# Stacked graph network on molecules: filter convolutions, layer norms, graph convolutions

A Trainium2 kernel in Tile, and a series of changes to it. Each change is traced through the code, then its result is given.

`sparse_stack` permutes each molecule's atoms, packs near edges into fixed slots in DRAM, and runs two filter layers with graph convolutions at the end; `dense_stack` runs only when `flag` is above zero. The main loop makes three chunks per pair of molecules: TensorE forms filters and gathers, ScalarE applies activations and copies gathers out of PSUM, and VectorE forms messages and slot sums. Work per group of up to four pairs lives in generators held in queues. `slot` gives one queue a turn, then gives one to the queue named in `owing`, whose `yield True` left a `ps_n` bank unread. Tile sets the semaphores and the pools' slot waits, and `in_order` adds dependencies between successive loop instructions of one engine.

## The inputs

The reference program's inputs, by name, type and shape:

~~~text
x: float32 [128, 64, 128]
adj: float32 [128, 64, 64]
L0_gnn_widths: float32 [20]
L0_gnn_offsets: float32 [20]
L0_gnn_w_in2f: float32 [128, 128]
L0_gnn_fw1: float32 [20, 128]
L0_gnn_fb1: float32 [128]
L0_gnn_fw2: float32 [128, 128]
L0_gnn_fb2: float32 [128]
L0_gnn_ow1: float32 [128, 128]
L0_gnn_ob1: float32 [128]
L0_gnn_ow2: float32 [128, 128]
L0_gnn_ob2: float32 [128]
L1_gnn_W1: float32 [128, 64]
L1_gnn_b1: float32 [128]
L1_gnn_W2: float32 [128, 128]
L1_gnn_b2: float32 [128]
L1_gnn_Wa: float32 [128, 128]
L1_gnn_Wd1: float32 [128, 128]
L1_gnn_bd1: float32 [128]
L1_gnn_Wd2: float32 [128, 128]
L1_gnn_bd2: float32 [128]
L2_gnn_W0: float32 [128, 128]
L2_gnn_b0: float32 [128]
L2_gnn_W1: float32 [128, 128]
L2_gnn_b1: float32 [128]
L2_gnn_W2: float32 [128, 128]
L2_gnn_b2: float32 [128]
L3_gnn_W: float32 [128, 128]
L3_gnn_b: float32 [128]
~~~

## The kernel

This version passes the check below. Parts that the changes do not touch are left out, as marked.

~~~python
from collections import deque
from contextlib import ExitStack, nullcontext
import numpy as np
import concourse.bass as bass
import concourse.tile as tile
from concourse import mybir
from concourse.masks import make_identity
from concourse._compat import with_exitstack
F32 = mybir.dt.float32
AF = mybir.ActivationFunctionType
ALU = mybir.AluOpType
AX = mybir.AxisListType
PSUM = bass.MemoryType.PSUM
DRAM = bass.MemoryType.DRAM
P = 128
A = 64
EDGES = A * A
C = 128
CUTOFF = 5.0
NG0 = 20
NG1 = 64
LN_EPS = 1e-5
GCN_EPS = 1e-6
MAGIC = 1.5 * 2.0**23
PI = float(np.pi)
TINY = float(np.finfo(np.float32).tiny)
# ... lines 27 to 30 left out
CAPS = ((30, 21, 18, 17, 16, 14, 13, 12), (33, 23, 21, 19, 18, 17, 16, 15))
SLOTS = tuple(sum(c) for c in CAPS)
BASES = tuple(tuple(sum(c[:r]) for r in range(8)) for c in CAPS)
GSLOTS = tuple(8 * n for n in SLOTS)
CHUNKS = tuple(n // 3 for n in GSLOTS)
ROUNDS = (5, 4, 4, 4, 4, 3, 3, 3)
FAR = -1e30
X_LIMIT = 40.0
def offsets1():
    spacing = np.float32(CUTOFF) / np.float32(NG1 - 1)
    return np.append(np.arange(NG1 - 1, dtype=np.float32) * spacing, np.float32(CUTOFF))
@with_exitstack
def dense_stack(ctx: ExitStack, tc: tile.TileContext, t: dict, out: bass.AP):
    nc = tc.nc
    x, adj = t["x"], t["adj"]
    NB = x.shape[0]
    NP = NB // 2
    GS = 4
    const = ctx.enter_context(tc.tile_pool(name="const", bufs=1))
    dram = ctx.enter_context(tc.tile_pool(name="scratch", bufs=1, space=DRAM))
    edge = ctx.enter_context(tc.tile_pool(name="edge", bufs=3))
    work = ctx.enter_context(tc.tile_pool(name="work", bufs=2))
    node = ctx.enter_context(tc.tile_pool(name="node", bufs=2))
    ps_x = ctx.enter_context(tc.tile_pool(name="ps_x", bufs=2, space=PSUM))
    ps_w = ctx.enter_context(tc.tile_pool(name="ps_w", bufs=2, space=PSUM))
    ps_n = ctx.enter_context(tc.tile_pool(name="ps_n", bufs=2, space=PSUM))
    def dram_ap(ap, offset, dims):
        return bass.AP(tensor=ap.tensor, offset=ap.offset + offset, ap=dims)
    def load_matrix(name, rows=C, queue=nc.scalar):
        w = const.tile([rows, C], F32, name=f"w_{name}")
        queue.dma_start(w, t[name])
        return w
    def load_column(name, queue=nc.scalar):
        b = const.tile([P, 1], F32, name=f"c_{name}")
        queue.dma_start(b, t[name].rearrange("(p o) -> p o", o=1))
        return b
    def load_row(name, times=1, queue=nc.scalar):
        b = const.tile([1, times * C], F32, name=f"r_{name}")
        queue.dma_start(b, dram_ap(t[name], 0, [[0, 1], [0, times], [1, C]]))
        return b
    def loads(n):
        layer, b = divmod(n, NB)
        groups = 4 if layer == 0 else 2
        span, rows = EDGES // groups, P // groups
        d = edge.tile([P, span], F32, tag="d", name=f"d_{n}")
        for g in range(groups):
            nc.sync.dma_start(
                d[g * rows : (g + 1) * rows, :],
                dram_ap(adj, b * EDGES + g * span, [[0, rows], [1, span]]),
            )
        w = edge.tile([P, EDGES], F32, tag="w", name=f"w_{n}")
        nc.sync.dma_start(w, dram_ap(weight_dram[layer], b * EDGES, [[0, P], [1, EDGES]]))
        return d, w
    ident = const.tile([P, P], F32, name="ident")
    make_identity(nc, ident)
    ones = const.tile([1, P], F32, name="ones")
    nc.vector.memset(ones, 1.0)
    neg_half = const.tile([P, NP], F32, name="neg_half")
    nc.gpsimd.memset(neg_half, -0.5)
    half_pi = const.tile([P, 1], F32, name="half_pi")
    nc.vector.memset(half_pi, PI / 2)
    x_all = const.tile([P, NP, C], F32, name="x_all")
# ... lines 93 to 95 left out
    rc_dram = dram.tile([NB, EDGES], F32, name="rc_dram")
    a2_dram = dram.tile([NB, EDGES], F32, name="a2_dram")
# ... lines 98 to 100 left out
    for q in range(4):
        cut = slice(q * 1024, (q + 1) * 1024)
        dd = work.tile([NB, 1024], F32, tag="a", name=f"rc_d{q}", bufs=3)
        nc.sync.dma_start(dd, adj_rows[:, cut])
        r = work.tile([NB, 1024], F32, tag="h", name=f"rc_r{q}")
# ... lines 106 to 111 left out
        rc = work.tile([NB, 1024], F32, tag="p", name=f"rc_{q}")
# ... lines 113 to 119 left out
    def act(*args, **kw):
        nonlocal n_act
        n_act += 1
        with tc.issue_after(table.ins) if n_act <= 400 else nullcontext():
            return nc.scalar.activation(*args, **kw)
    neg_off = [const.tile([P, 1], F32, name=f"neg_off{i}") for i in range(2)]
    coeff0 = const.tile([P, 1], F32, name="coeff0")
    width0 = const.tile([P, 1], F32, name="width0")
    fw1 = const.tile([P, 4, C], F32, name="fw1")
# ... lines 129 to 144 left out
    w1t = const.tile([P, 2, C], F32, name="w1t")
    nc.gpsimd.memset(w1t, 0.0)
    def filter_layer(layer):
# ... lines 148 to 173 left out
        p["nb1"] = const.tile([P, 1], F32, name=f"nb1_{layer}")
        nc.vector.tensor_scalar(p["nb1"], p["b1"], -1.0, None, ALU.mult)
        u = ps_n.tile([P, 512], F32, tag="n", name=f"shift_{layer}")
        nc.tensor.matmul(u[:, 0:1], lhsT=p["w2"], rhs=p["b1"], start=True, stop=True)
        p["b2s"] = const.tile([P, 1], F32, name=f"b2s_{layer}")
# ... lines 179 to 184 left out
    def late_constants():
# ... lines 186 to 193 left out
        a_all = g["a"] = const.tile([P, NP, A], F32, name="a_all")
# ... lines 195 to 198 left out
        eye = const.tile([P, A], F32, name="eye")
        nc.vector.tensor_add(eye, ident[:, 0:A], ident[:, A : 2 * A])
        deg = const.tile([P, NP], F32, name="deg")
# ... lines 202 to 206 left out
        g["dinv2"] = const.tile([P, NP], F32, name="dinv2")
        g["dinv3"] = const.tile([P, NP], F32, name="dinv3")
        some = const.tile([P, NP], F32, name="some")
# ... lines 210 to 216 left out
        for i in (2, 3):
            g[f"blk{i}"] = const.tile([P, GS, P], F32, name=f"blk{i}")
            nc.gpsimd.memset(g[f"blk{i}"], 0.0)
            yield
    def layernorm(y, dst, n, name):
        stats = node.tile([P, n, 6], F32, tag=f"st{n}", name=f"st_{name}")
        mv = node.tile([P, n, 2], F32, tag=f"mv{n}", name=f"mv_{name}")
# ... lines 224 to 227 left out
        rstd = node.tile([P, n], F32, tag=f"rs{n}", name=f"rs_{name}")
# ... lines 229 to 238 left out
    def node_before(layer, p):
        w = layers[layer]
        tp = ps_n.tile([P, 512], F32, tag="n", name=f"xT_{layer}_{p}")
        nc.tensor.transpose(tp[:, 0:P], x_all[:, p, :], ident)
        xt = node.tile([P, P], F32, tag="xt", name=f"xt_{layer}_{p}")
        nc.vector.tensor_copy(xt, tp[:, 0:P])
        yield
        yp = ps_n.tile([P, 512], F32, tag="n", name=f"yT_{layer}_{p}")
        nc.tensor.matmul(yp[:, 0:P], lhsT=w["win"], rhs=xt, start=True, stop=True)
        y = node.tile([P, P], F32, tag="y", name=f"y_{layer}_{p}", bufs=3)
# ... lines 249 to 251 left out
    def node_after(layer, p, agg):
        w = layers[layer]
        u = ps_n.tile([P, 512], F32, tag="n", name=f"u_{layer}_{p}")
        nc.tensor.matmul(
            u[:, 0:P], lhsT=w["o1"], rhs=agg.rearrange("f b i -> f (b i)"), start=True, stop=True
        )
        a = node.tile([P, P], F32, tag="na", name=f"na_{layer}_{p}")
        act(a, u[:, 0:P], AF.Abs, bias=w["c1"])
        h = node.tile([P, P], F32, tag="nh", name=f"nh_{layer}_{p}")
        nc.vector.tensor_scalar(h, u[:, 0:P], w["c1"], 0.0, ALU.add, ALU.max)
        yield
        act(a, a, AF.Exp, scale=-1.0)
        yield
        act(a, a, AF.Ln, scale=0.5, bias=half)
        yield
        nc.vector.tensor_add(h, h, a)
        yield
        o = ps_n.tile([P, 512], F32, tag="n", name=f"o_{layer}_{p}")
        nc.tensor.matmul(o[:, 0:P], lhsT=ones, rhs=w["c2"], start=True, stop=False)
        nc.tensor.matmul(o[:, 0:P], lhsT=h, rhs=w["o2"], start=False, stop=True)
        y = node.tile([P, 1, C], F32, tag="ny", name=f"ny_{layer}_{p}")
        nc.vector.tensor_add(y[:, 0, :], o[:, 0:P], x_all[:, p, :])
        yield
        yield from layernorm(y, x_all[:, p : p + 1, :], 1, f"{layer}_{p}")
    def elu(ps, bias, name, twice=False):
        m = node.tile([P, 512], F32, tag="em", name=f"em_{name}")
        r = node.tile([P, 512], F32, tag="er", name=f"er_{name}")
# ... lines 279 to 289 left out
    def graph_convs(k):
        pairs = slice(k * GS, (k + 1) * GS)
        xs = x_all[:, pairs, :]
        def bank(name):
            ps = ps_n.tile([P, 512], F32, tag="n", name=f"{name}_{k}")
            return ps, ps.rearrange("p (s c) -> p s c", s=GS)
        def normal(i):
# ... lines 297 to 307 left out
            nT = node.tile([P, GS, P], F32, tag=f"nT{i}", name=f"nT{i}_{k}")
# ... lines 309 to 311 left out
        def times(name, lhs, rhs):
            flat, ps = bank(name)
            for s in range(GS):
                nc.tensor.matmul(ps[:, s, :], lhsT=lhs(s), rhs=rhs(s), start=True, stop=True)
            y = node.tile([P, GS, P], F32, tag="gy", name=f"gy_{name}_{k}")
            nc.vector.tensor_copy(y, ps)
            return y
        def biased(name, bias, lhs, rhs):
            flat, ps = bank(name)
            nc.tensor.matmul(flat, lhsT=ones, rhs=bias, start=True, stop=False)
            for s in range(GS):
                nc.tensor.matmul(ps[:, s, :], lhsT=lhs(s), rhs=rhs(s), start=False, stop=s == GS - 1)
            return ps
# ... lines 325 to 328 left out
        xt = node.tile([P, 512], F32, tag="gxt", name=f"gxt_{k}")
# ... lines 330 to 343 left out
        z = node.tile([P, GS, C], F32, tag="gz", name=f"gz2_{k}")
# ... lines 345 to 351 left out
        z = node.tile([P, GS, C], F32, tag="gz", name=f"gz3_{k}")
# ... lines 353 to 358 left out
    half = const.tile([P, 1], F32, name="half")
    nc.vector.memset(half, 0.5)
    neg_one = const.tile([P, 1], F32, name="neg_one")
    nc.vector.memset(neg_one, -1.0)
    def gaussians(n, d):
        w = layers[n // NB]
        act(d, d, AF.Square, bias=w["off"])
        act(d, d, AF.Exp, scale=w["coeff"])
    def halves(layer, k, weights, agg):
        if layer == 0:
            q, h = 2 * (k // 2), k % 2
# ... lines 370 to 377 left out
    def weigh(n, k, y, weights):
        v = weights[:, k * 1024 : (k + 1) * 1024].rearrange("f (i j) -> f i j", j=A)
        o = (n % 2) * A
        nc.gpsimd.tensor_tensor(
            v, v, y[:, o : o + A].unsqueeze(1).to_broadcast([P, 16, A]), ALU.mult
        )
    def filter_in(c):
        w = c["w"]
        ps = ps_x.tile([P, 2, 512], F32, tag="x", name=f"px_{c['id']}")
        for j, (group, col) in enumerate(c["at"]):
            nc.tensor.matmul(
                ps[:, j, :], lhsT=w["w1"][:, group, :], rhs=c["d"][:, col : col + 512],
                start=True, stop=True,
            )
        a = work.tile([P, 2, 512], F32, tag="a", name=f"a_{c['id']}", bufs=3)
        act(a, ps, AF.Abs, bias=w["b1"])
        act(a, a, AF.Exp, scale=-1.0)
        act(a, a, AF.Ln, scale=0.5, bias=half)
        c["ps"], c["a"] = ps, a
    def hidden(c):
        c["h"] = work.tile([P, 2, 512], F32, tag="h", name=f"h_{c['id']}")
        nc.vector.scalar_tensor_tensor(c["h"], c["ps"], c["w"]["nb1"], c["a"], ALU.max, ALU.add)
    def filter_out(c):
        c["pw"] = []
        for j in range(2):
            pw = ps_w.tile([P, 512], F32, tag="w", name=f"pw_{c['id']}_{j}")
            nc.tensor.matmul(pw, lhsT=c["w"]["w2"], rhs=c["h"][:, j, :], start=True, stop=True)
            c["pw"].append(pw)
    def message(c):
        m = work.tile([P, 2, 512], F32, tag="p", name=f"m_{c['id']}")
        for j in range(2):
            nc.vector.scalar_tensor_tensor(
                m[:, j, :], c["pw"][j], c["w"]["b2s"], c["wv"][:, j, :], ALU.add, ALU.mult
            )
        c["m"] = m
    def collect(c):
        nc.vector.tensor_reduce(
            c["av"], c["m"].rearrange("f q (i j) -> f q i j", j=A), AX.X, ALU.add
        )
        if c["done"] is not None:
            background.append(c["done"])
    urgent, background = deque(), deque([late_constants()])
    def run(queue, n):
        while queue and n:
            try:
                next(queue[0])
                n -= 1
            except StopIteration:
                queue.popleft()
    N = 2 * NB
# ... lines 428 to 430 left out
    for k in range(4):
        weigh(0, k, feats[0, 0], loaded[0][1])
    def then(layer, p, agg):
        yield from node_after(layer, p, agg)
        if layer == 1 and p % GS == GS - 1:
            background.append(graph_convs(p // GS))
# ... lines 437 to 449 left out
    for n in range(N):
# ... lines 451 to 455 left out
        if b % 2 == 0:
            agg = node.tile([P, 2, A], F32, tag="agg", name=f"agg_{layer}_{p}")
# ... lines 458 to 477 left out
def sparse_stack(ctx: ExitStack, tc: tile.TileContext, t: dict, out: bass.AP, flag):
    nc = tc.nc
    x, adj = t["x"], t["adj"]
    NB = x.shape[0]
    NP = NB // 2
    GS = 4
    GROUPS = [[slice(GS * q, GS * (q + 1)) for q in range(NP // GS)]] * 2
    GROUPS[1] = GROUPS[1][:-1] + [slice(NP - 4, NP - 2), slice(NP - 2, NP - 1), slice(NP - 1, NP)]
    NS = NP // 8
    const = ctx.enter_context(tc.tile_pool(name="sconst", bufs=1))
    dram = ctx.enter_context(tc.tile_pool(name="sscratch", bufs=1, space=DRAM))
    edge = ctx.enter_context(tc.tile_pool(name="sedge", bufs=2))
    ps_n = ctx.enter_context(tc.tile_pool(name="sps_n", bufs=2, space=PSUM))
    places = [const.tile([NB, A], F32, name=f"place{i}") for i in range(2)]
    odd = const.tile([P, 5 + NS], F32, name="odd")
    nc.gpsimd.memset(odd, 0.0)
    with (
        tc.tile_pool(name="count", bufs=1) as pre,
        tc.tile_pool(name="count_ps", bufs=1, space=PSUM) as ps_pre,
    ):
        entries = pre.tile([NB, A, A], F32, name="entries")
        some = pre.tile([NB, A, A], BF16, name="some")
        near = pre.tile([NB, A, A], BF16, name="near")
# ... lines 501 to 505 left out
        def count(v, name):
            n = A
            while n > 2:
                n //= 2
                w = pre.tile([NB, A, n], BF16, tag=f"half{n}", name=f"{name}{n}")
                nc.vector.tensor_add(w, v[:, :, 0:n], v[:, :, n : 2 * n])
                v = w
            total = pre.tile([NB, A], F32, name=name)
            nc.vector.tensor_add(total, v[:, :, 0], v[:, :, 1])
            return total
        tie = pre.tile([NB, A], I32, name="tie")
        nc.gpsimd.iota(tie, pattern=[[-1, A]], base=A - 1, channel_multiplier=0)
        order = pre.tile([NB, A], F32, name="order")
        nc.vector.tensor_copy(order, tie)
        caps = pre.tile([NB, 2, 8], F32, name="caps")
        most = pre.tile([NB, 8], F32, name="most")
# ... lines 522 to 528 left out
        def rank(i, number):
            key = pre.tile([NB, A], F32, name=f"key{i}")
            nc.vector.scalar_tensor_tensor(key, number, float(A), order, ALU.mult, ALU.add)
            before = pre.tile([NB, A, A], BF16, tag="before", name=f"before{i}")
# ... lines 533 to 537 left out
            r_i = pre.tile([NB, A], I32, name=f"r_i{i}")
            nc.vector.tensor_copy(r_i, rank)
            p_i = pre.tile([NB, A], I32, name=f"p_i{i}")
# ... lines 541 to 546 left out
        def crowded(i, number):
            over = pre.tile([NB, 8, A], F32, tag="over", name=f"over{i}")
# ... lines 549 to 552 left out
            crowd = pre.tile([NB, 8], F32, name=f"crowd{i}")
# ... lines 554 to 560 left out
        below = pre.tile([NB, A * A], BF16, name="below")
# ... lines 562 to 566 left out
        ):
            w1 = pre.tile([k, C], F32, name=f"w1_{i}")
            nc.scalar.dma_start(w1, t[w])
            b1 = pre.tile([P, 1], F32, name=f"b1_{i}")
# ... lines 571 to 573 left out
            one = pre.tile([k, 1], F32, name=f"one_{i}")
            nc.gpsimd.memset(one, 1.0)
            u = ps_pre.tile([P, 1], F32, name=f"sum_{i}")
# ... lines 577 to 579 left out
    work = ctx.enter_context(tc.tile_pool(name="swork", bufs=2))
    node = ctx.enter_context(tc.tile_pool(name="snode", bufs=2))
    ps_x = ctx.enter_context(tc.tile_pool(name="sps_x", bufs=1, space=PSUM))
    ps_g = ctx.enter_context(tc.tile_pool(name="sps_g", bufs=1, space=PSUM))
    ps_w = ctx.enter_context(tc.tile_pool(name="sps_w", bufs=2, space=PSUM))
    compacting = ctx.enter_context(ExitStack())
    cpt = compacting.enter_context(tc.tile_pool(name="scompact", bufs=1))
    rings, blocks = [], {}
    def dram_ap(ap, offset, dims):
        return bass.AP(tensor=ap.tensor, offset=ap.offset + offset, ap=dims)
    fence, latest, kind = None, None, None
    def act(out_, in_, func, **kw):
        nonlocal fence, latest, kind
        now = func == AF.Sin
        if kind is None or now != kind:
            fence = latest
            if not now:
                ctx_ = tc.issue_after(fence.ins) if fence is not None else nullcontext()
                with ctx_:
                    fence = nc.scalar.preload_act_table_set("natural_log_exp_and_others")
            kind = now
        with tc.issue_after(fence.ins) if fence is not None else nullcontext():
            latest = nc.scalar.activation(out_, in_, func, **kw)
        return latest
    def in_order(first):
        block = nc.cur_bb.bb.instructions
        start = next(k for k in reversed(range(len(block))) if block[k] is first) + 1
        last_of = {}
        engines = (nc.tensor, nc.scalar, nc.vector, nc.gpsimd, nc.sync)
        names = {e.engine for e in engines}
        for ins in block[start:]:
            if ins.engine not in names:
                continue
            if ins.engine in last_of:
                tc.add_manual_dep(
# ... lines 615 to 621 left out
    ident = const.tile([P, P], F32, name="ident")
    make_identity(nc, ident)
    ones = const.tile([3, P], BF16, name="ones")
    nc.vector.memset(ones, 1.0)
    neg_half = const.tile([P, NP], F32, name="neg_half")
    nc.gpsimd.memset(neg_half, -0.5)
    half_pi = const.tile([P, 1], F32, name="half_pi")
    nc.vector.memset(half_pi, PI / 2)
    half = const.tile([P, 1], F32, name="half")
    nc.vector.memset(half, 0.5)
    neg_one = const.tile([P, 1], F32, name="neg_one")
    nc.vector.memset(neg_one, -1.0)
    row_i = const.tile([P, 5], I32, name="row_i")
# ... lines 635 to 641 left out
    row = const.tile([P, 5], F32, name="row")
    nc.vector.tensor_copy(row, row_i)
    near = row[:, 3:4]
    a_all = const.tile([P, NP, A + 1], F32, name="a_all")
    a_pairs = adj.rearrange("(p b) i j -> (b i) p j", b=2)
    x_all = const.tile([P, NP, C], F32, name="x_all")
    x_pairs = x.rearrange("(p b) n c -> (b n) p c", b=2)
    codes = []
    for i in range(2):
        codes.append(const.tile([P, A], F32, name=f"code{i}"))
        nc.vector.tensor_scalar(codes[i], places[i], row[:, 2:3], None, ALU.add)
    index = const.tile([P, NP], U32, name="index")
    for i, v in enumerate((codes[0], places[1])):
        tp = ps_n.tile([P, 512], F32, tag="n", name=f"goes_t{i}")
        nc.tensor.transpose(tp[0:A, 0:P], v, ident)
        by_pair = tp[0:A, 0:P].rearrange("i (p b) -> i p b", b=2)
        for b in range(2):
            to = slice(b * A, (b + 1) * A)
            nc.vector.tensor_copy(a_all[to, :, A] if i else index[to, :], by_pair[:, :, b])
    code_dram = []
    for i in range(2):
        code = const.tile([P, A], BF16, name=f"code_b{i}")
        nc.vector.tensor_copy(code, codes[i])
        code_dram.append(dram.tile([NB, A], BF16, name=f"code_dram{i}"))
        nc.sync.dma_start(code_dram[i], code)
    perm = [dram.tile([P, A + (p > 7)], F32, name=f"perm{p}") for p in range(NP)]
    perm_again = [dram.tile([P, A + 1], F32, name=f"perm_again{p}") for p in range(8)]
    rows1 = [dram.tile([16 * A, 2, 40], F32, name=f"rows{s}") for s in range(NS)]
    slots = {
        (layer, name): [dram.tile([P, SLOTS[layer]], dt, name=f"{name}{layer}_dram{s}") for s in range(NS)]
# ... lines 672 to 675 left out
    def part(s):
        return slice(8 * s, 8 * (s + 1))
    def load_matrix(name, rows=C):
        w = const.tile([rows, C], F32, name=f"w_{name}")
        nc.scalar.dma_start(w, t[name])
        return w
    def column(name):
        return t[name].rearrange("(p o) -> p o", o=1)
    def load_column(name):
        b = const.tile([P, 1], F32, name=f"c_{name}")
        nc.scalar.dma_start(b, column(name))
        return b
    def load_terms(name):
        b = const.tile([1, C], F32, name=f"r_{name}")
        nc.scalar.dma_start(b, t[name].rearrange("(o p) -> o p", o=1))
        part_ = const.tile([1, 3, C], BF16, name=f"p_{name}")
# ... lines 692 to 695 left out
        terms = const.tile([3, GS, C], BF16, name=f"t_{name}")
# ... lines 697 to 699 left out
    def load_rows(name):
        b = const.tile([P, C], F32, name=f"b_{name}")
        nc.scalar.dma_start(b, dram_ap(t[name], 0, [[0, P], [1, C]]))
        return b
    def big(name, n=640):
        return cpt.tile([P, 640], F32, tag="big", name=name, bufs=8)[:, 0:n]
    def scatter(into, rows, at):
        nc.gpsimd.indirect_dma_start(
            out=into, out_offset=bass.IndirectOffsetOnAxis(ap=at, axis=0),
            in_=rows, in_offset=None,
        )
    def permuted(s, again=False):
        wide = A + (s > 0 or again)
        into = perm_again if again else perm[8 * s : 8 * (s + 1)]
        for k in range(8):
            p = 8 * s + k
            scatter(into[k][:, :], a_all[:, p, 0:wide], index[:, p : p + 1])
            yield
        ad = big(f"ad{s}{'again' if again else ''}", 8 * (A + 1)).rearrange("p (r j) -> p r j", r=8)
        for k in range(8):
            nc.sync.dma_start(
                ad[16 * k : 16 * (k + 1), :, 0:wide], into[k].rearrange("(q r) j -> q r j", r=8)
            )
        permuted_rows[s] = ad
        yield
    def goes_on(s):
        goes[s] = cpt.tile([P, 8], U32, tag="goes", name=f"goes{s}", bufs=3)
        nc.vector.tensor_scalar(goes[s], permuted_rows[s][:, :, A], row[:, 4:5], None, ALU.add)
    def pack(layer, s, d, j):
        n = SLOTS[layer]
        dc = cpt.tile([P, n], F32, tag=f"dc{layer}", name=f"dc{layer}_{s}")
        jc = cpt.tile([P, n], BF16, tag=f"jc{layer}", name=f"jc{layer}_{s}")
        for r in range(8):
# ... lines 733 to 735 left out
            yield
        nc.sync.dma_start(slots[layer, "d"][s], dc)
        nc.sync.dma_start(slots[layer, "j"][s], jc)
        w = cpt.tile([P, n], F32, tag=f"w{layer}", name=f"w{layer}_{s}")
        if layer == 0:
# ... lines 741 to 750 left out
            nc.vector.scalar_tensor_tensor(w, dc, 0.0, w, ALU.is_lt, ALU.mult)
        else:
            nc.gpsimd.tensor_tensor(w, dc, dc, ALU.mult)
        nc.sync.dma_start(slots[layer, "w"][s], w)
        stored.add((layer, s))
        yield
    def compact(s):
        ahead = permuted(s + 1) if 0 < s < NS - 1 else iter(())
        if 0 < s < NS - 2:
            load_set(s + 2)
# ... lines 761 to 766 left out
        at = cpt.tile([P, 8, 40], U16, tag="at", name=f"at{s}", bufs=2)
# ... lines 768 to 797 left out
        for k in sorted(set(ROUNDS)):
            rows = slice(ROUNDS.index(k), 8 - ROUNDS[::-1].index(k))
            nc.vector.tensor_scalar(
                same[:, rows, 39], top[:, rows, 8 * k - 1], FAR / 2, None, ALU.is_gt
            )
        nc.vector.tensor_reduce(odd[:, 5 + s : 6 + s], same[:, :, 0:40], AX.XY, ALU.add)
# ... lines 804 to 808 left out
        if s > 0:
            side.append(spread(s, comb))
        else:
            side.append(spread_first(comb))
    def spread(s, comb):
        for r in range(8):
            scatter(
                rows1[s].rearrange("q a k -> q (a k)"),
                comb[:, r, :, :].rearrange("p a k -> p (a k)"), goes[s][:, r : r + 1],
            )
            yield
        rows = big(f"rows{s}").rearrange("p (r a k) -> p r a k", r=8, a=2)
        nc.sync.dma_start(rows, rows1[s].rearrange("(q r) a k -> q r a k", r=8))
        yield
        yield
        yield from pack(1, s, rows[:, :, 0, :], rows[:, :, 1, :])
    def spread_first(comb):
        yield from permuted(0, True)
        yield
        goes_on(0)
        yield from spread(0, comb)
    def settle():
        odds = const.tile([P, 1], F32, name="odds")
        nc.vector.tensor_reduce(odds, odd, AX.X, ALU.add)
        nc.vector.tensor_scalar(odds, odds, 0.0, None, ALU.is_gt)
        one = const.tile([P, 1], F32, name="one")
        nc.gpsimd.memset(one, 1.0)
        u = ps_n.tile([P, 512], F32, tag="n", name="odd_sum")
        nc.tensor.matmul(u[0:1, 0:1], lhsT=odds, rhs=one, start=True, stop=True)
        nc.vector.tensor_copy(flag, u[0:1, 0:1])
    def loads(n):
        layer, p = divmod(n, NP)
        size = GSLOTS[layer]
        s, at = p // 8, (p % 8) * 2 * size
        assert (layer, s) in stored, "slots are read before they are written"
        d = edge.tile([P, GSLOTS[1]], F32, tag="d", name=f"d_{n}", bufs=3)
        j = edge.tile([P, GSLOTS[1]], BF16, tag="j", name=f"j_{n}")
        w = edge.tile([P, GSLOTS[1]], F32, tag="w", name=f"w_{n}")
        def load(to, name, first, n):
            nc.sync.dma_start(to, dram_ap(slots[layer, name][s], first, [[0, to.shape[0]], [1, n]]))
        if layer == 0:
            third = 2 * size // 3
            for q in range(3):
                load(d[32 * q : 32 * (q + 1), 0:third], "d", at + q * third, third)
            d = d[0:96, 0:third]
        for b in range(2):
            rows, first = slice(A * b, A * (b + 1)), at + b * size
            if layer == 1:
                load(d[rows, 0:size], "d", first, size)
            load(j[rows, 0:size], "j", first, size)
            load(w[rows, 0:size], "w", first, size)
        return d, j, w
    def load_set(s):
        nc.sync.dma_start(a_all[:, part(s), 0:A], a_pairs[:, part(s), :])
        nc.sync.dma_start(x_all[:, part(s), :], x_pairs[:, part(s), :])
    load_set(0)
    permuted_rows, goes, hots = {}, {}, {}
    side = deque()
    def run(queue, n):
        held = None
        while queue and n:
            try:
                held = next(queue[0])
                n -= 1
            except StopIteration:
                queue.popleft()
        return held
    run(deque([permuted(0), compact(0)]), -1)
    neg_off = [const.tile([P, 1], F32, name=f"neg_off{i}") for i in range(2)]
    coeff0 = const.tile([P, 1], F32, name="coeff0")
    width0 = const.tile([P, 1], F32, name="width0")
    fw1 = const.tile([P, C], F32, name="fw1")
# ... lines 881 to 895 left out
    w1t = const.tile([P, C], F32, name="w1t")
    def filter_layer(layer):
        win, w2, b1, b2, o1, c1, o2, c2 = (
            ("L0_gnn_w_in2f", "L0_gnn_fw2", "L0_gnn_fb1", "L0_gnn_fb2")
            + ("L0_gnn_ow1", "L0_gnn_ob1", "L0_gnn_ow2", "L0_gnn_ob2")
            if layer == 0
            else ("L1_gnn_WaT", "L1_gnn_W2T", "L1_gnn_b1", "L1_gnn_b2")
            + ("L1_gnn_Wd1T", "L1_gnn_bd1", "L1_gnn_Wd2T", "L1_gnn_bd2")
        )
# ... lines 905 to 909 left out
        return dict(
            layer=layer,
            w1=fw1 if layer == 0 else w1t,
            coeff=coeff0[0:96] if layer == 0 else coeff1,
            off=neg_off[0][0:96] if layer == 0 else neg_off[1],
            b1=load_column(b1),
            b2=load_column(b2),
# ... lines 917 to 931 left out
    g0 = const.tile([P, 1], F32, name="g0")
# ... lines 933 to 935 left out
    u = ps_n.tile([P, 512], F32, tag="n", name="zero_x")
    nc.tensor.matmul(u[:, 0:1], lhsT=fw1[0:32, :], rhs=g0[0:32], start=True, stop=True)
    h0 = const.tile([P, 1], F32, name="h0")
    act(h0, u[:, 0:1], AF.Exp, bias=w["b1"])
    act(h0, h0, AF.Ln, scale=0.5, bias=half)
    u = ps_n.tile([P, 512], F32, tag="n", name="zero_w")
    nc.tensor.matmul(u[:, 0:1], lhsT=w["w2"], rhs=h0, start=True, stop=True)
    zero_filter = const.tile([P, 1], F32, name="zero_filter")
    nc.vector.tensor_add(zero_filter, u[:, 0:1], w["b2"])
    def late_constants():
        eye = const.tile([P, A], F32, name="eye")
        nc.vector.tensor_add(eye, ident[:, 0:A], ident[:, A : 2 * A])
        deg = const.tile([P, NP], F32, name="deg")
# ... lines 949 to 953 left out
        g["dinv2"] = const.tile([P, NP], F32, name="dinv2")
        g["dinv3"] = const.tile([P, NP], F32, name="dinv3")
        some = const.tile([P, NP], F32, name="some")
# ... lines 957 to 963 left out
    def bank(name, n=GS):
        ps = ps_n.tile([P, 512], F32, tag="n", name=name)[:, 0 : n * P]
        return ps, ps.rearrange("p (s c) -> p s c", s=n)
    def by_pair(v):
        return v.rearrange("p (s c) -> p s c", c=P)
    def tiled(name, n, q):
        tag = f"c{q % 2}" if n == GS else f"c_{q}"
        return rings[0].tile([P, n * P], F32, tag=tag, name=f"{name}_{q}", bufs=4)
    def once(name, n, q):
        if n < GS and rings:
            return tiled(name, n, q)
        return node.tile([P, GS * P], F32, tag=name, name=f"{name}_{q}", bufs=1)[:, 0 : n * P]
    def layernorm(y, dst, n, name):
        stats = node.tile([P, GS, 6], F32, tag="st", name=f"st_{name}")[:, 0:n]
        mv = node.tile([P, GS, 2], F32, tag="mv", name=f"mv_{name}")[:, 0:n]
# ... lines 979 to 981 left out
        rstd = node.tile([P, GS], F32, tag="rs", name=f"rs_{name}")[:, 0:n]
# ... lines 983 to 992 left out
    def node_before(layer, q):
        w = layers[layer]
        name = f"{layer}_{q}"
        xs = x_all[:, GROUPS[layer][q], :]
        n = xs.shape[1]
        flat, ps = bank(f"xT_{name}", n)
        for s in range(n):
            nc.tensor.transpose(ps[:, s, :], xs[:, s, :], ident)
        yield True
        xt = node.tile([P, 512], F32, tag="xt", name=f"xt_{name}", bufs=1)[:, 0 : n * P]
# ... lines 1003 to 1011 left out
        y = node.tile([P, n, C], F32, tag=f"y{n}", name=f"ys_{name}", bufs={GS: 3, 2: 1, 1: 2}[n])
# ... lines 1013 to 1015 left out
    zblk = const.tile([P, GS, P], F32, name="zblk")
    nc.gpsimd.memset(zblk, 0.0)
    def zero_share(q, agg):
        n, first = agg.shape[1], GROUPS[0][q].start
        rows = node.tile([P, GS, A], F32, tag="zr", name=f"zr_{q}")[:, 0:n]
        for s in range(n):
            nc.sync.dma_start(rows[:, s, :], perm[first + s][:, 0:A])
        yield
        yield
        for b in range(2):
            at = slice(b * A, (b + 1) * A)
            nc.vector.tensor_scalar(zblk[at, :, at], rows[at], 0.0, None, ALU.is_equal)
        yield
        _, ps = bank(f"zT_{q}", n)
        for s in range(n):
            nc.tensor.transpose(ps[:, s, :], zblk[:, s, :], ident)
        yield True
        zt = by_pair(once("zt", n, q))
        act(zt, ps, AF.Copy)
        yield
        _, ps = bank(f"zs_{q}", n)
        y = feats[0, q]
        for s in range(n):
            nc.tensor.matmul(ps[:, s, :], lhsT=y[:, s, :], rhs=zt[:, s, :], start=True, stop=True)
        yield True
        nc.vector.scalar_tensor_tensor(agg, ps, zero_filter, agg, ALU.mult, ALU.add)
        yield
    def node_after(layer, q, agg):
        w = layers[layer]
        name = f"{layer}_{q}"
        n, first = agg.shape[1], GROUPS[layer][q].start
        codes = node.tile([P, GS * P], BF16, tag="cb", name=f"cb_{name}")[:, 0 : n * P]
        nc.sync.dma_start(codes, dram_ap(code_dram[layer], first * P, [[0, P], [1, n * P]]))
        if layer == 0:
            yield from zero_share(q, agg)
        u, _ = bank(f"u_{name}", n)
        nc.tensor.matmul(
            u, lhsT=w["o1"], rhs=agg.rearrange("f s r -> f (s r)"), start=True, stop=True
        )
        yield True
        a = once("na", n, q)
        act(a, u, AF.Abs, bias=w["c1"])
        act(a, a, AF.Exp, scale=-1.0)
        h = once("nh", n, q)
        nc.vector.tensor_scalar(h, u, w["c1"], 0.0, ALU.add, ALU.max)
        yield
        act(a, a, AF.Ln, scale=0.5, bias=half)
        back = once("bk", n, q)
        nc.vector.tensor_scalar(back, codes, row[:, 0:1], None, ALU.is_equal)
        back = by_pair(back)
        yield
        nc.vector.tensor_add(h, h, a)
        yield
        _, ps = bank(f"o_{name}", n)
        for s in range(n):
            nc.tensor.matmul(
                ps[:, s, :], lhsT=h[:, s * P : (s + 1) * P], rhs=w["o2"], start=True, stop=True
            )
        yield True
        o = by_pair(once("no", n, q))
        act(o, ps, AF.Copy)
        yield
        _, ps = bank(f"back_{name}", n)
        for s in range(n):
            nc.tensor.matmul(ps[:, s, :], lhsT=back[:, s, :], rhs=o[:, s, :], start=True, stop=True)
        yield True
        y = by_pair(once("ny", n, q))
        xs = x_all[:, GROUPS[layer][q], :]
        nc.vector.tensor_add(y, ps, xs)
        yield
        yield from layernorm(y, xs, n, name)
        if layer == 1:
            if n < GS:
                yield from graph_convs(q)
            else:
                convs[q % 2].append(graph_convs(q))
    def elu(ps, bias, i, q):
        n = ps.shape[1] // P
        m, r = tiled(f"em{i}", n, q), tiled(f"er{i}", n, q)
        nc.vector.tensor_scalar(m, ps, bias, 0.0, ALU.add, ALU.min)
        nc.vector.tensor_scalar(r, ps, bias, 0.0, ALU.add, ALU.max)
        yield
# ... lines 1098 to 1104 left out
    def graph_convs(q):
        pairs = GROUPS[1][q]
        xs = x_all[:, pairs, :]
        n = xs.shape[1]
        blk = blocks[q % 2 if n == GS else q]
        def scaled(i):
            dinv = g[f"dinv{i}"]
            for h in range(2):
                at = slice(h * A, (h + 1) * A)
                nc.gpsimd.tensor_tensor(
                    blk[at, :, at], a_all[at, pairs, 0:A],
                    dinv[at, pairs].unsqueeze(2).to_broadcast([A, n, A]), ALU.mult,
                )
        def normal(i):
            _, ps = bank(f"nT{i}_{q}", n)
            for s in range(n):
                nc.tensor.transpose(ps[:, s, :], blk[:, s, :], ident)
            yield True
            nT = by_pair(tiled(f"nTs{i}", n, q))
            dinv = g[f"dinv{i}"]
            nc.vector.tensor_mul(nT, ps, dinv[:, pairs].unsqueeze(2).to_broadcast([P, n, P]))
            return nT
# ... lines 1127 to 1181 left out
        b = 2 * pairs.start
        nc.sync.dma_start(out[b : b + 2 * n].rearrange("(s b) n c -> (b n) s c", b=2), z)
        yield
    def gaussians(n, step):
        d, w = slot_data[n][0], layers[n // NP]
        d = d[:, 0 : GSLOTS[1]] if n >= NP else d
        if step == 0:
            act(d, d, AF.Square, scale=-1.0, bias=w["off"])
        else:
            act(d, d, AF.Exp, scale=w["coeff"])
    def one_hot(n):
        _, j, wt = slot_data[n]
        size = GSLOTS[n // NP]
        hots[n] = edge.tile([P, GSLOTS[1]], F32, tag="hot", name=f"hot_{n}")
        nc.vector.scalar_tensor_tensor(
            hots[n][:, 0:size], j[:, 0:size], near, wt[:, 0:size], ALU.is_equal, ALU.mult
        )
    def filter_in(c):
        w, k, n = c["w"], c["k"], c["size"]
        d = slot_data[c["n"]][0]
        ps = ps_x.tile([P, 2, 512], F32, tag="x", name=f"px_{c['id']}")
        for b in range(2):
            if w["layer"] == 0:
                q, col = divmod((3 * b + k) * n, 2 * n)
                rows = slice(32 * q, 32 * (q + 1))
            else:
                rows, col = slice(A * b, A * (b + 1)), k * n
            nc.tensor.matmul(
                ps[:, b, 0:n], lhsT=w["w1"][rows, :], rhs=d[rows, col : col + n],
                start=True, stop=True,
            )
        h = work.tile([P, 2, CHUNKS[1]], F32, tag="h", name=f"h_{c['id']}", bufs=3)
        c["h"] = h[:, :, 0:n]
        act(c["h"], ps[:, :, 0:n], AF.Exp, bias=w["b1"])
        act(c["h"], c["h"], AF.Ln, scale=0.5, bias=half)
    def filter_out(c):
        c["pw"] = []
        for b in range(2):
            ps = ps_w.tile([P, 512], F32, tag="w", name=f"pw_{c['id']}_{b}")
            nc.tensor.matmul(
                ps[:, 0 : c["size"]], lhsT=c["w"]["w2"], rhs=c["h"][:, b, :], start=True, stop=True
            )
            c["pw"].append(ps)
    def gather(c):
        ps = ps_g.tile([P, 2, 512], F32, tag="g", name=f"pg_{c['id']}")
        n = c["size"]
        at = slice(c["k"] * n, (c["k"] + 1) * n)
        y = feats[c["at"]][:, c["s"], :]
        for b in range(2):
            rows = slice(A * b, A * (b + 1))
            nc.tensor.matmul(
                ps[:, b, 0:n], lhsT=y[rows, :], rhs=hots[c["n"]][rows, at],
                start=True, stop=True,
            )
        g_ = work.tile([P, 2, CHUNKS[1]], F32, tag="g", name=f"g_{c['id']}")
        c["g"] = g_[:, :, 0:n]
        act(c["g"], ps[:, :, 0:n], AF.Copy)
    def message(c):
        n, k, size = c["n"], c["k"], c["size"]
        if k == 0:
            m = work.tile([P, 2, GSLOTS[1]], F32, tag="m", name=f"m_{n}")
            messages[n] = m[:, :, 0 : 3 * size]
        at = slice(k * size, (k + 1) * size)
        for b in range(2):
            nc.vector.scalar_tensor_tensor(
                messages[n][:, b, at], c["pw"][b][:, 0:size], c["w"]["b2"], c["g"][:, b, :],
                ALU.add, ALU.mult,
            )
        if k == 2:
            sums.append(slot_sums(c, messages.pop(n)))
    def slot_sums(c, m):
        (layer, q), s = c["at"], c["s"]
        v = m.rearrange("f b (g k) -> f b g k", k=SLOTS[layer])
        if s == 0:
            n = GROUPS[layer][q].stop - GROUPS[layer][q].start
            agg = node.tile([P, GS, P], F32, tag="agg", name=f"agg_{layer}_{q}")
            aggs[layer, q] = agg[:, 0:n]
        agg = aggs[layer, q]
        av = agg[:, s, :].rearrange("f (b g r) -> f b g r", b=2, r=8)
        for r in range(8):
            nc.vector.tensor_reduce(
# ... lines 1263 to 1265 left out
            yield
        if s == agg.shape[1] - 1:
            if layer == 1 and s < GS - 1:
                last.append(deque([node_after(layer, q, agg)]))
            else:
                nodes.append(node_after(layer, q, agg))
    befores, nodes, convs, sums = deque(), deque(), (deque(), deque()), deque()
    last = []
    slot_data, messages, aggs = {}, {}, {}
    def gathering():
        for s in range(1, NS):
            yield from compact(s)
        while side:
            yield
        settle()
        yield
        yield from late_constants()
    N = 2 * NP
# ... lines 1284 to 1291 left out
    def ahead(n):
        layer, p = divmod(n + GS, NP)
        for q, group in enumerate(GROUPS[layer]):
            if group.start == p:
                befores.append(node_before(layer, q))
    owing = None
    def slot(queue):
        nonlocal owing
        if not queue:
            return
        before, owing = owing, None
        held = run(queue, 1)
        if before is not None and before is not queue:
            run(before, 1)
        if held:
            owing = queue
    block = nc.cur_bb.bb.instructions
    before_loop = block[-1]
    past = [None] * 2
    for i in range(3 * N + 2):
# ... lines 1312 to 1316 left out
        if i == 3 * (NP + 1):
            assert not early and not side, "edges are still to be gathered"
            compacting.close()
            rings.append(ctx.enter_context(tc.tile_pool(name="srings", bufs=4)))
            for lane in (0, 1, *range(NP // GS - 1, len(GROUPS[1]))):
                group = GROUPS[1][lane]
                blocks[lane] = rings[0].tile(
                    [P, group.stop - group.start, P], F32, name=f"blocks{lane}", bufs=1
                )
                nc.gpsimd.memset(blocks[lane], 0.0)
        if n < N:
            layer, p = divmod(n, NP)
            q = next(q for q, group in enumerate(GROUPS[layer]) if p < group.stop)
            c = dict(
                id=f"{n}_{k}", n=n, k=k, s=p - GROUPS[layer][q].start, at=(layer, q), w=layers[layer],
                size=CHUNKS[layer],
            )
            if k == 0:
# ... lines 1335 to 1338 left out
                one_hot(n)
            filter_in(c)
        slot(nodes)
        if k < 2:
            slot(befores)
        for queue in last:
            slot(queue)
        if c2 is not None:
            filter_out(c2)
            message(c2)
        slot(convs[0])
        if k < 2 and n + 1 < N:
            gaussians(n + 1, k)
        if c1 is not None:
            gather(c1)
        slot(convs[1] if convs[0] or convs[1] else nodes)
        for queue in last:
            slot(queue)
        past = [c, c1]
    run(sums, -1)
    while nodes or convs[0] or convs[1] or any(last):
        for queue in (nodes, *convs, *last):
            slot(queue)
    in_order(before_loop)
@with_exitstack
def tile_gnn_stack(ctx: ExitStack, tc: tile.TileContext, t: dict, out: bass.AP):
    nc = tc.nc
    keep = ctx.enter_context(tc.tile_pool(name="keep", bufs=1))
    flag = keep.tile([1, 1], I32, name="flag")
    sparse_stack(tc, t, out, flag)
    general = nc.values_load(flag[0:1, 0:1], min_val=0, max_val=P)
    with tc.If(general > 0):
        dense_stack(tc, t, out)
_TRANSPOSED = ["L1_gnn_W1", "L1_gnn_W2", "L1_gnn_Wa", "L1_gnn_Wd1", "L1_gnn_Wd2", "L3_gnn_W"]
def kernel(**inputs):
# ... lines 1374 to 1376 left out
    for name, a in inputs.items():
        a = np.asarray(a)
        given[f"{name}T" if name in _TRANSPOSED else name] = a.T if name in _TRANSPOSED else a
    given["neg_offsets"] = -offsets1()
    nc = _bacc.Bacc("TRN2", target_bir_lowering=False, num_devices=1)
    arrays, t = {}, {}
    for name, a in given.items():
        a = np.ascontiguousarray(a)
        arrays[f"in_{name}_dram"] = a
        t[name] = nc.dram_tensor(
            f"in_{name}_dram", a.shape, mybir.dt.from_np(a.dtype), kind="ExternalInput"
        ).ap()
    out = nc.dram_tensor("out_0_dram", given["x"].shape, F32, kind="ExternalOutput").ap()
# ... lines 1390 to 1394 left out
~~~

## The check

Each version is built for the chip and then run in the instruction-level simulator with its race detector on. The run must end, and the outputs must be finite and agree with the reference within bounds. A version can fail by a data race (a PSUM bank conflict among them), a semaphore race, a deadlock, NaN or inf, wrong values, a read of memory that it has not written, or a refusal by the build. The simulator fills memory that was never written with NaN and refuses most reads of bytes that still belong to an earlier tile. Tile gives a tile its slot at its first write; tiles of one tag take their slots in the order in which the code first writes them, while other ready work may be reordered; a deadlock over slots is found when the kernel is built.

## Change 1, to the kernel above

This one passes the check and is taken as given; a later change starts from it.

~~~diff
--- before.py
+++ after.py
@@ -1040,6 +1040,17 @@
         yield True
         nc.vector.scalar_tensor_tensor(agg, ps, zero_filter, agg, ALU.mult, ALU.add)
         yield
+    def load_nodes(layer, q):
+        first, n = GROUPS[layer][q].start, GROUPS[layer][q].stop - GROUPS[layer][q].start
+        codes = node.tile([P, GS * P], BF16, tag="cb", name=f"cb_{layer}_{q}")[:, 0 : n * P]
+        nc.sync.dma_start(codes, dram_ap(code_dram[layer], first * P, [[0, P], [1, n * P]]))
+        node_codes[layer, q] = codes
+        if layer == 0:
+            rows = node.tile([P, GS, A], F32, tag="zr", name=f"zr_{q}")
+            for s in range(GS):
+                nc.sync.dma_start(rows[:, s, :], perm[first + s][:, 0:A])
+            zero_rows[q] = rows
+    zero_rows, node_codes = {}, {}
     def node_after(layer, q, agg):
         w = layers[layer]
         name = f"{layer}_{q}"
~~~

## Change 2, on top of change 1

This one passes the check and is taken as given; some later changes start from it.

~~~diff
--- before.py
+++ after.py
@@ -1016,12 +1016,8 @@
     zblk = const.tile([P, GS, P], F32, name="zblk")
     nc.gpsimd.memset(zblk, 0.0)
     def zero_share(q, agg):
-        n, first = agg.shape[1], GROUPS[0][q].start
-        rows = node.tile([P, GS, A], F32, tag="zr", name=f"zr_{q}")[:, 0:n]
-        for s in range(n):
-            nc.sync.dma_start(rows[:, s, :], perm[first + s][:, 0:A])
-        yield
-        yield
+        n = agg.shape[1]
+        rows = zero_rows.pop(q)
         for b in range(2):
             at = slice(b * A, (b + 1) * A)
             nc.vector.tensor_scalar(zblk[at, :, at], rows[at], 0.0, None, ALU.is_equal)
@@ -1054,9 +1050,8 @@
     def node_after(layer, q, agg):
         w = layers[layer]
         name = f"{layer}_{q}"
-        n, first = agg.shape[1], GROUPS[layer][q].start
-        codes = node.tile([P, GS * P], BF16, tag="cb", name=f"cb_{name}")[:, 0 : n * P]
-        nc.sync.dma_start(codes, dram_ap(code_dram[layer], first * P, [[0, P], [1, n * P]]))
+        n = agg.shape[1]
+        codes = node_codes.pop((layer, q))
         if layer == 0:
             yield from zero_share(q, agg)
         u, _ = bank(f"u_{name}", n)
@@ -1308,8 +1303,6 @@
     owing = None
     def slot(queue):
         nonlocal owing
-        if not queue:
-            return
         before, owing = owing, None
         held = run(queue, 1)
         if before is not None and before is not queue:
@@ -1347,22 +1340,25 @@
                     ahead(n)
                 if n + 2 < N:
                     slot_data[n + 2] = loads(n + 2)
+                if c["s"] == min(2, len(range(NP)[GROUPS[layer][q]]) - 1):
+                    load_nodes(layer, q)
                 one_hot(n)
             filter_in(c)
         slot(nodes)
-        if k < 2:
+        if k < 2 and befores:
             slot(befores)
         for queue in last:
             slot(queue)
         if c2 is not None:
             filter_out(c2)
             message(c2)
-        slot(convs[0])
+        if convs[0]:
+            slot(convs[0])
         if k < 2 and n + 1 < N:
             gaussians(n + 1, k)
         if c1 is not None:
             gather(c1)
-        slot(convs[1] if convs[0] or convs[1] else nodes)
+        slot(convs[1])
         for queue in last:
             slot(queue)
         past = [c, c1]
~~~

## Change 3, on top of change 2

~~~diff
--- before.py
+++ after.py
@@ -1352,13 +1352,12 @@
         if c2 is not None:
             filter_out(c2)
             message(c2)
-        if convs[0]:
-            slot(convs[0])
+        slot(convs[0])
         if k < 2 and n + 1 < N:
             gaussians(n + 1, k)
         if c1 is not None:
             gather(c1)
-        slot(convs[1])
+        slot(convs[1] if convs[0] or convs[1] else nodes)
         for queue in last:
             slot(queue)
         past = [c, c1]
~~~

The change calls slot(convs[0]) in every iteration and gives the slot call after gather(c1) to nodes when both convs queues are empty. Two things are to be checked: whether owing still has each tag n bank of ps_n read out before a third is first written, and whether node_codes and zero_rows hold their entries whenever the more frequent turns start node_after.

In the version it starts from, `slot` has no early return: a call on an empty queue writes no bank and gives `before` its turn. With both convs queues empty, `slot(convs[0])` therefore clears `owing` ahead of the added `slot(nodes)`, which can leave only one bank open. The next call either finds `before is queue`, so the same generator reads its bank, or writes at most one second bank and then runs `before`. In `zero_share` and `node_after` the turn after each `yield True` reads its bank and ends on a plain `yield`, so two slots suffice.

`load_nodes` runs at `k == 0` of the pair with `s` equal to `min(2, len - 1)`. `node_after` is created only when `slot_sums` of the group's last pair ends, and that begins in `message` at `k == 2`, two iterations behind. That is seven iterations after the load for four pairs, four for smaller groups, so both pops find their entries. With convs empty, `nodes` had at most two turns per iteration and now has at least two; otherwise their number is unchanged, and a repayment can only move earlier. No slot is released later in code order.

Verdict: it passes the check.

Result: the version passed the check.

## Change 4, to the kernel above

~~~diff
--- before.py
+++ after.py
@@ -1351,7 +1351,7 @@
             gaussians(n + 1, k)
         if c1 is not None:
             gather(c1)
-        slot(convs[1] if convs[0] or convs[1] else nodes)
+        slot(convs[1])
         for queue in last:
             slot(queue)
         past = [c, c1]
~~~

The change makes the later slot call always take convs[1], so nodes no longer receives that turn when both convs queues are empty. Two things are to be checked: whether a bank recorded in owing is read out before ps_n needs its slot again, and whether node_after reads each agg tile before slot_sums, earlier in vector order, must write into its slot.

In layer 0 both convs queues are empty, since only `layer == 1` fills them. `slot(convs[1])` then returns at `if not queue:`, writes no bank and keeps `owing`, so the two `ps_n` slots hold. For `agg`, turns decide. A layer-0 `node_after` has 15 printed yields, seven in `zero_share`, before `layernorm` adds its own. `nodes` now gets 12 direct turns per group, and a repayment only at `slot(befores)`, with `k < 2` and the group's one `node_before` still queued. Each group finishes later relative to the loop.

Tag `agg`, with two slots, could be caught too, but group q+2 first writes it after step 4q+8's last message. Tag `y4` comes earlier: it has three slots, and the last read of group q's tile is the `lhsT=y[:, s, :]` matmul in `zero_share`. `node_before` of group q+3, queued at step 4q+8, waits for that slot; the line that writes the tile is left out, and if it is ScalarE's, behind it waits `act(c["g"], ...)` of a gather. `ps_g` has one slot, so TensorE's next gather waits for that copy, and the delayed `zero_share` matmul stands behind that gather. The circle is closed.

Verdict: it deadlocks.

Result: the version deadlocked.

~~~text
DeadlockException: Deadlock detected!
Tile ys_0_5_2873 (needed by I-2874, InstActivation from kernel.py::602) is waiting for a slot of tag 'y4' of pool 'snode' (bufs=3); all of that tag's slots are held by ys_0_2_1428, ys_0_3_1822, ys_0_4_2348.
Tile pg_16_2_2932 (needed by I-2933, InstMatmult from kernel.py::1232) is waiting for a slot of tag 'g' of pool 'sps_g' (bufs=1); all of that tag's slots are held by pg_16_1_2882.
Tile d_20_3024 (needed by I-3027, InstDMACopy from kernel.py::848) is waiting for a slot of tag 'd' of pool 'sedge' (bufs=3); all of that tag's slots are held by d_17_2606, d_18_2772, d_19_2900.
If the tiles on a line above must be live at the same time, raise bufs= for their tag or give some of them another tag.
  line 1390, in kernel: with tile.TileContext(nc) as tc:
~~~

## Change 5, on top of change 2

~~~diff
--- before.py
+++ after.py
@@ -1050,8 +1050,9 @@
     def node_after(layer, q, agg):
         w = layers[layer]
         name = f"{layer}_{q}"
-        n = agg.shape[1]
-        codes = node_codes.pop((layer, q))
+        n, first = agg.shape[1], GROUPS[layer][q].start
+        codes = node.tile([P, GS * P], BF16, tag="cb", name=f"cb_{name}")[:, 0 : n * P]
+        nc.sync.dma_start(codes, dram_ap(code_dram[layer], first * P, [[0, P], [1, n * P]]))
         if layer == 0:
             yield from zero_share(q, agg)
         u, _ = bank(f"u_{name}", n)
~~~

The change has node_after allocate and load its own cb tile again, while load_nodes still loads one for the same group into node_codes. Two things are to be checked: whether the two cb slots suffice when each group first writes two tiles of that tag and reads only one, and whether the codes DMA's place in the sync order leaves no cycle of waits.

Tag `cb` has two slots. The tile that `load_nodes` writes now has its DMA as only accessor, since nothing pops `node_codes`, so its slot is free once that DMA has landed. The tile of `node_after` is read once, by the `tensor_scalar` that fills `back`. `nodes` runs one generator to its end before the next, so `back` of a group is emitted before the following group's codes DMA. Until `last` fills, at any `cb` write at most one such tile still lacks its read; the other slot frees by earlier code.

For its slot, a codes DMA on sync till then waits only for an earlier codes DMA, or for a `back` already emitted on VectorE whose own codes DMA stands ahead on sync. `code_dram` is filled before the loop. The small layer-1 groups in `last` can overlap, but their `node_after` starts after the final `loads(n + 2)`, so a waiting codes DMA delays no edge load. No yield is added or removed, so every turn of `nodes`, and with it each read of `agg` and `feats`, keeps its place. No wait points forward into a circle.

Verdict: it passes the check.

Result: the version passed the check.
